# A change to a kernel

A Trainium2 kernel in Tile for eight cores. Each change is traced through the code before it is run; then its result is given, and at the end why.

## The inputs

From the reference program:

~~~python
kernel_name = 'mk_early_fusion_d1_tok_img768_r4_190a8d'
~~~

The reference program's inputs, by name, type and shape, before any split over the cores:

~~~text
x: bfloat16 [32, 3, 96, 96]
txt: bfloat16 [32, 128, 192]
L0_tok_W: bfloat16 [192, 768]
L0_tok_b: bfloat16 [192]
L0_tok_cls_tok: bfloat16 [1, 1, 192]
L0_tok_pos_emb: bfloat16 [1, 37, 192]
L0_attn_W_qkv: bfloat16 [192, 4608]
L0_attn_b_qkv: bfloat16 [4608]
L0_attn_W_proj: bfloat16 [1536, 192]
L0_attn_b_proj: bfloat16 [192]
L0_ffn_gate_w: bfloat16 [8, 192]
L0_ffn_w13: bfloat16 [8, 1024, 192]
L0_ffn_w2: bfloat16 [8, 192, 512]
L0_ffn_norm_w: bfloat16 [8, 192]
~~~

## The kernel

This version passes the check below.

~~~python
import contextlib
import ml_dtypes
import numpy as np
import concourse.bass as bass
import concourse.tile as tile
from concourse import mybir
F32 = mybir.dt.float32
F16 = mybir.dt.float16
BF16 = mybir.dt.bfloat16
AF = mybir.ActivationFunctionType
ALU = mybir.AluOpType
AX = mybir.AxisListType
PSUM = bass.MemoryType.PSUM
DRAM = bass.MemoryType.DRAM
D = 192
T = 165
NI = 37
NX = 128
CAP = 1650.0
ROWS = 8 * T
RSC = float(1.0 / np.sqrt(np.float32(192.0)))
HOLD = 4
def input_shard_spec():
    c8 = ("core_a", "core_b", "hbm")
    return {
        "x": (c8, None, None, None),
        "txt": (c8, None, None),
        "L0_ffn_w13": (c8, None, None),
        "L0_ffn_w2": (c8, None, None),
        "L0_ffn_norm_w": (c8, None),
    }
def kernel(tc, ins, outs):
    nc = tc.nc
    out = outs[0]
    groups = [list(range(8))]
    k = np.arange(128)[:, None]
    m = np.arange(128)[None, :]
    one = np.ones((128, 128))
    selm = np.zeros((128, 4 * NI))
    for c in range(4 * NI):
        selm[c % NI, c] = 1.0
        selm[NI if c % NI == 0 else NI + 1, c] = 1.0
    pmv = np.tile(np.concatenate([np.ones(8), np.zeros(8)])[None, :], (128, 1))
    cst_np = np.concatenate([k == m, k < m, one, (k < NI) * one, (k < 2 * NI) * one, (m >= NI) * one, (m >= 2 * NI) * one,
                             selm, pmv], axis=1).astype(np.float16)
    NCST = cst_np.shape[1]
    cst_d = nc.inline_tensor(cst_np, name="cst16")
    idb_d = nc.inline_tensor(np.eye(128).astype(ml_dtypes.bfloat16), name="cstid")
    with contextlib.ExitStack() as st:
        sm = st.enter_context(tc.tile_pool(name="small", bufs=4))
        cp = st.enter_context(tc.tile_pool(name="const", bufs=1))
        dr = st.enter_context(tc.tile_pool(name="dram", bufs=1, space=DRAM))
        pbig = st.enter_context(tc.tile_pool(name="pbig", bufs=3, space=PSUM))
        pe_ = st.enter_context(tc.tile_pool(name="pe", bufs=2, space=PSUM))
        stw = st.enter_context(contextlib.ExitStack())
        w1 = stw.enter_context(tc.tile_pool(name="work1", bufs=1))
        wk = stw.enter_context(tc.tile_pool(name="work", bufs=2))
        stp = stw.enter_context(contextlib.ExitStack())
        pro = stp.enter_context(tc.tile_pool(name="pro", bufs=1, side="right"))
        def big():
            return pbig.tile([128, 1024], F32, name="big")
        warm = cp.tile([128, 512], BF16, name="warm")
        nc.vector.memset(warm[:], 0.0)
        idb = cp.tile([128, 128], BF16, name="idb")
        nc.sync.dma_start(out=idb[:], in_=idb_d[:, :])
        xs = pro.tile([96, 12, 96], BF16, name="w13d")
        nc.scalar.dma_start(out=xs[:], in_=ins["x"].rearrange("b c y w -> y (b c) w"))
        tokw = pro.tile([128, 1536], BF16, name="w13s")[0:96, :].rearrange("p (i f) -> p i f", i=2)
        nc.sync.dma_start(out=tokw, in_=ins["L0_tok_W"].rearrange("(i e) f -> e i f", e=96))
        txt = pro.tile([NX, 4, D], BF16, name="txt")
        nc.scalar.dma_start(out=txt[:], in_=ins["txt"].rearrange("b t d -> t b d"))
        W = ins["L0_attn_W_qkv"]
        bq = ins["L0_attn_b_qkv"][:].unsqueeze(0)
        wA = [w1.tile([128, 1536], BF16, name=f"wA{c}") for c in range(3)]
        wB = [w1.tile([128, 1536], BF16, name=f"wB{c}") for c in range(3)]
        def wload(c):
            s_ = slice(c * 1536, (c + 1) * 1536)
            nc.sync.dma_start(out=wB[c][0:64, :], in_=W[128:192, s_])
            nc.sync.dma_start(out=wA[c][:], in_=W[0:128, s_])
            nc.gpsimd.dma_start(out=wB[c][127:128, :], in_=bq[:, s_])
        tab = pro.tile([NI + 2, D], BF16, name="tab")
        nc.sync.dma_start(out=tab[0:NI, :], in_=ins["L0_tok_pos_emb"][0])
        nc.scalar.dma_start(out=tab[NI:NI + 1, :], in_=ins["L0_tok_cls_tok"][0])
        nc.scalar.dma_start(out=tab[NI + 1:NI + 2, :], in_=ins["L0_tok_b"][:].unsqueeze(0))
        cst = cp.tile([128, NCST], F16, name="cst")
        nc.sync.dma_start(out=cst[:], in_=cst_d[:, :])
        wload(2)
        wload(1)
        wload(0)
        bproj = w1.tile([128, D], BF16, name="bproj")
        nc.sync.dma_start(out=bproj[:], in_=ins["L0_attn_b_proj"][:].unsqueeze(0).to_broadcast([128, D]))
        w2s = pro.tile([96, 2, 512], BF16, name="w2s")
        nc.sync.dma_start(out=w2s[:], in_=ins["L0_ffn_w2"][0].rearrange("(a p) h -> p a h", p=96))
        nwa = pro.tile([128, 2], BF16, name="nwa")
        nw = ins["L0_ffn_norm_w"][0].unsqueeze(1)
        nc.gpsimd.dma_start(out=nwa[:, 0:1], in_=nw[0:128, :])
        nc.gpsimd.dma_start(out=nwa[0:64, 1:2], in_=nw[128:192, :])
        nc.gpsimd.dma_start(out=nwa[64:128, 1:2], in_=nw[128:192, :])
        gate8 = pro.tile([8, D], BF16, name="gate8")
        nc.gpsimd.dma_start(out=gate8[:], in_=ins["L0_ffn_gate_w"][:, :])
        mhalf = cp.tile([128, 4], F32, name="mhalf")
        nc.vector.memset(mhalf[:], -0.5)
        ebase = cp.tile([128, 4], F32, name="ebase")
        nc.vector.memset(ebase[:], float(np.e))
        pT = w1.tile([96, 2368], BF16, name="pT")[0:48, :].rearrange("p (a b) -> p a b", a=16)
        nc.vector.memset(pT[:, :, 0:4 * NI:NI], 0.0)
        mv1 = cp.tile([128, 6, 2], F32, name="mv1")
        nc.vector.memset(mv1[:], 1.0)
        mv2 = cp.tile([128, 6, 2], F32, name="mv2")
        nc.vector.memset(mv2[:], 1.0)
        a16s = []
        for i in range(2):
            t_ = w1.tile([83, 4, 166], F16, name=f"a16_{i}")
            nc.vector.memset(t_[:, :, 165:166], 0.0)
            a16s.append(t_)
        zT = [cp.tile([128, 3, n_], F16, name=f"zT{n_}") for n_ in (512, 256)]
        nc.gpsimd.memset(zT[0][:, :, 495:512], 0.0)
        nc.gpsimd.memset(zT[1][:, :, 165:256], 0.0)
        idn = cst[:, 0:128]
        selb = pro.tile([NI + 2, 4 * NI], BF16, name="selb")
        def cm_(i, rows, cols):
            return cst[0:rows, i * 128:i * 128 + cols]
        ntok = [NX] * 4 + [3 * NI, NI]
        st.enter_context(tc.manual_schedule(engines={mybir.EngineType.PE, mybir.EngineType.Activation, mybir.EngineType.DVE, mybir.EngineType.Pool}))
        def keep_warm(n):
            wps = big()
            for _ in range(n):
                nc.tensor.matmul(wps[:, 0:512], warm[:, 0:128], warm[:], start=True, stop=True)
        keep_warm(12)
        tr = pro.tile([96, 2, 16, 3, 16], BF16, name="ew1")
        wt = w1.tile([96, 16, D], BF16, name="wp")[0:48]
        xr = pro.tile([96, 4, 6, 48], BF16, name="ew0")
        for b in range(4):
            nc.vector.tensor_copy(xr[:, b].rearrange("y g (c p) -> y g c p", c=3), xs[:, 3 * b:3 * b + 3, :].rearrange("y c (g p) -> y g c p", g=6))
        for i in range(2):
            nc.vector.tensor_copy(tr[:, i], tokw[:, i, :].rearrange("e (c py px) -> e py c px", c=3, py=16))
        def xflip(b, eng):
            pp = pe_.tile([48, 6, 96], BF16, name="pE")
            for gx in range(6):
                nc.tensor.transpose(pp[:, gx, :], xr[:, b, gx, :], idb[0:96, 0:96])
            o0 = b * NI + 1
            eng(pT[:, :, o0:o0 + 36].rearrange("p py (gy gx) -> p py gy gx", gx=6),
                pp[:].rearrange("p gx (gy py) -> p py gy gx", py=16))
        xflip(0, nc.scalar.copy)
        xflip(1, nc.vector.tensor_copy)
        xflip(2, nc.scalar.copy)
        def wflip():
            for i in range(2):
                pp = pbig.tile([48, 16, 128], BF16, name="big")
                for py in range(16):
                    nc.tensor.transpose(pp[:, py, 0:96], tr[:, i, py].rearrange("e c px -> e (c px)"), idb[0:96, 0:96])
                nc.vector.tensor_copy(wt[:, 0:8, i * 96:(i + 1) * 96], pp[:, 0:8, 0:96])
                nc.scalar.copy(wt[:, 8:16, i * 96:(i + 1) * 96], pp[:, 8:16, 0:96])
        hsrc = [txt[:, b, :] for b in range(4)] + [None, None]
        def tokens(i):
            nt = ntok[4 + i]
            c0 = 3 * NI * i
            po = big()
            for c in range(16):
                nc.tensor.matmul(po[0:nt, 0:D], pT[:, c, c0:c0 + nt], wt[:, c, :], start=(c == 0), stop=False)
            nc.tensor.matmul(po[0:nt, 0:D], selb[:, c0:c0 + nt], tab[:], start=False, stop=True)
            h_ = pro.tile([128, D], F32, name=f"himg{i}")
            nc.scalar.copy(h_[0:nt, :], po[0:nt, 0:D])
            hsrc[4 + i] = h_
        def stats(h, nt, mv):
            bs = sm.tile([128, 6], F32, name="bs")
            nc.vector.bn_stats(bs[0:nt, :], h[0:nt, :])
            nc.vector.bn_aggr(mv[0:nt, :], bs[0:nt, :])
        def rsq(dst, src, mu=None, nb=None):
            t_ = sm.tile([128, 4], F32, name="lnt")
            n_ = dst.shape[1]
            nc.gpsimd.tensor_scalar(t_[:, 0:n_], src, 1e-5, None, op0=ALU.add)
            nc.gpsimd.tensor_tensor(dst, t_[:, 0:n_], mhalf[:, 0:n_], op=ALU.pow)
            nc.vector.scalar_tensor_tensor(nb, mu, -1.0, dst, op0=ALU.mult, op1=ALU.mult)
        def hilo(v32, nt, hl):
            nc.vector.tensor_sub(hl[0:nt, 192:256], v32[0:nt, 128:192], hl[0:nt, 128:192])
            nc.vector.tensor_sub(hl[0:nt, 256:384], v32[0:nt, 0:128], hl[0:nt, 0:128])
        def transp(hl, nt):
            pp = pbig.tile([128, 3, 128], F16, name="big")
            for c in range(3):
                nc.tensor.transpose(pp[:, c, 0:nt], hl[0:nt, c * 128:(c + 1) * 128], cm_(0, nt, nt))
            return pp
        hnT = [w1.tile([128, 3, T], F16, name=f"hnT{b}") for b in range(4)]
        hnI = w1.tile([128, 2, 4 * NI], F16, name="hnI")
        hres = [None] * 6
        hls = {}
        def ln1a(i):
            nt = ntok[i]
            h = hsrc[i]
            hn = wk.tile([128, D], F32, name="hn")
            hl = wk.tile([128, 384], F16, name="hl")
            nc.scalar.activation(hl[0:nt, 0:192], h[0:nt, :], AF.Identity, bias=nb1t[0:nt, i:i + 1], scale=rs1[i][0:nt, :])
            nc.vector.tensor_scalar(hn[0:nt, :], h[0:nt, :], mv1[0:nt, i, 0:1], rs1[i][0:nt, :], op0=ALU.subtract, op1=ALU.mult)
            hilo(hn, nt, hl)
            nc.vector.memset(hl[0:nt, 255:256], 1.0)
            hls[i] = hl
        def ln1b(i):
            nt = ntok[i]
            pp = transp(hls[i], nt)
            if i < 4:
                nc.scalar.copy(hnT[i][:, :, NI:T], pp[:, :, 0:nt])
            else:
                c0 = (i - 4) * 3 * NI
                for bl in range(nt // NI):
                    nc.vector.tensor_copy(hnT[(i - 4) * 3 + bl][:, :, 0:NI], pp[:, :, bl * NI:(bl + 1) * NI])
                nc.scalar.copy(hnI[:, :, c0:c0 + nt], pp[:, 0:2, 0:nt])
        def residual(i):
            nt = ntok[i]
            hr = cp.tile([128, D], F32, name=f"hres{i}")
            nc.gpsimd.tensor_tensor(hr[0:nt, :], hsrc[i][0:nt, :], bproj[0:nt, :], op=ALU.add)
            hres[i] = hr
        rs1t = cp.tile([128, 6], F32, name="rs1t")
        nb1t = cp.tile([128, 6], F32, name="nb1t")
        rs1 = [rs1t[:, i:i + 1] for i in range(6)]
        def rsq1(i0, i1):
            rsq(rs1t[:, i0:i1], mv1[:, i0:i1, 1], mv1[:, i0:i1, 0], nb1t[:, i0:i1])
        wpair = [None] * 2
        def dup(c):
            nc.vector.tensor_copy(wB[c][64:127, :], wB[c][0:63, :])
            if c < 2:
                wpair[c] = []
                for i, w_ in enumerate((wA[c], wB[c])):
                    t_ = w1.tile([128, 4, 2, 64], BF16, name=f"wbp{c}{i}")
                    nc.vector.tensor_copy(t_[:].rearrange("p s g d -> p g s d"),
                                          w_[:].rearrange("p (g s d) -> p g s d", g=2, s=4)[:, :, :, 128:192])
                    wpair[c].append(t_)
        vd = [dr.tile([T, 1536], F16, name=f"vd{b}") for b in range(4)]
        vsbs = {}
        def vproj(i, hfs=(0, 1)):
            nt = ntok[i]
            if hfs[0] == 0:
                vsbs[i] = w1.tile([128, 1536], F16, name="vsb")
            vsb = vsbs[i]
            for hf in hfs:
                pv = big()
                for c in range(2):
                    for kt in range(2):
                        lw = hnI[:, kt, (i - 4) * 3 * NI:(i - 4) * 3 * NI + nt] if i >= 4 else hnT[i][:, kt, NI:T]
                        c0 = (hf * 2 + c) * 384
                        nc.tensor.matmul(pv[0:nt, c * 512:c * 512 + 384], lw, (wA, wB)[kt][2][:, c0:c0 + 384], start=(kt == 0), stop=(kt == 1))
                eng = nc.scalar.copy if hf else nc.vector.tensor_copy
                eng(vsb[0:nt, hf * 768:(hf + 1) * 768].rearrange("p (a b) -> p a b", a=2),
                    pv[0:nt, :].rearrange("p (a b) -> p a b", a=2)[:, :, 0:384])
            if hfs[-1] == 0:
                return
            if i < 4:
                nc.sync.dma_start(out=vd[i][NI:T, :], in_=vsb[0:nt, :])
            else:
                for bl in range(nt // NI):
                    nc.sync.dma_start(out=vd[(i - 4) * 3 + bl][0:NI, :], in_=vsb[bl * NI:(bl + 1) * NI, :])
        vt = [None] * 4
        def vload(b):
            rows = vd[b][:].rearrange("t (s d) -> (t s) d", d=D).rearrange("(h r) d -> r h d", r=T)
            v0 = wk.tile([83, 8, D], F16, name="v0")
            v1 = wk.tile([82, 8, D], F16, name="v1")
            nc.sync.dma_start(out=v0[:], in_=rows[0:83])
            nc.sync.dma_start(out=v1[:], in_=rows[83:165])
            vt[b] = (v0, v1)
        def v4(ap, g):
            return ap.rearrange("p (t s) -> p t s", s=8)[:, :, g * 4:g * 4 + 4]
        def qkproj(b, res):
            rhs_h = [hnT[b][:, kt, :] for kt in range(3)]
            qa = [wk.tile([128, ROWS], F16, name=f"qa{i}") for i in range(2)]
            qb = wk.tile([128, ROWS], F16, name="qb")
            ka = [wk.tile([128, ROWS], F16, name=f"ka{i}") for i in range(2)]
            kb = wk.tile([128, ROWS], F16, name="kb")
            res.extend([(qa[0], ka[0]), (qa[0], ka[1]), (qa[1], ka[0]), (qb, kb)])
            pend = []
            def flush():
                for f_ in pend:
                    f_()
                pend.clear()
            def lo_op(out_, pin, hi_):
                pend.append(lambda: nc.vector.tensor_sub(out_, pin, hi_))
            def chunk_a(which, g):
                dst = (qa, ka)[which]
                wk3 = (wA[which], wB[which], wA[which])
                ps = big()
                p4 = ps[:].rearrange("p (s t) -> p s t", s=4)
                for s4 in range(4):
                    c0 = (g * 4 + s4) * D
                    for kt in range(3):
                        nc.tensor.matmul(p4[:, s4, 0:T], wk3[kt][:, c0:c0 + 128], rhs_h[kt], start=(kt == 0), stop=(kt == 2))
                pin = p4[:, :, 0:T].rearrange("p s t -> p t s")
                nc.scalar.activation(v4(dst[0][:], g), pin, AF.Identity)
                flush()
                lo_op(v4(dst[1][:], g), pin, v4(dst[0][:], g))
            def chunk_b(which):
                ps = big()
                p4 = ps[:].rearrange("p (s t) -> p s t", s=4)
                for s4 in range(4):
                    for kt in range(3):
                        lw = wpair[which][kt % 2][:, s4].rearrange("p g d -> p (g d)")
                        nc.tensor.matmul(p4[:, s4, 0:T], lw, rhs_h[kt], start=(kt == 0), stop=(kt == 2))
                hi = (qb, kb)[which]
                flush()
                for g in range(2):
                    pin = p4[g * 64:(g + 1) * 64, :, 0:T].rearrange("p s t -> p t s")
                    (nc.vector.tensor_copy if which and g else nc.scalar.copy)(v4(hi[0:64, :], g), pin)
                    if which == 0:
                        lo_op(v4(qb[64:128, :], g), pin, v4(hi[0:64, :], g))
                if which == 1:
                    nc.gpsimd.tensor_copy(kb[64:128, :], kb[0:64, :])
            chunk_b(1)
            yield
            chunk_a(1, 0)
            yield
            chunk_a(1, 1)
            yield
            chunk_b(0)
            yield
            chunk_a(0, 0)
            yield
            chunk_a(0, 1)
            yield
            flush()
        oT = [None] * 4
        oI = w1.tile([96, 2, 3, 8 * NI], F16, name="oI")
        last_exp = [None]
        class Unit:
            def __init__(self, b, hp, pairs):
                self.b, self.hp, self.pairs = b, hp, pairs
                self.a16 = a16s[hp % 2]
                self.nm = sm.tile([83, 4], F32, name="nm")
                self.ss = sm.tile([83, 4], F32, name="ss")
            def energy(self, ih):
                h = self.hp * 2 + ih
                nm, a16 = self.nm, self.a16
                pE = pe_.tile([83, 2, T], F32, name="pE")
                for j in range(2):
                    q0 = h * T + j * 82
                    for n_, (q_, k_) in enumerate(self.pairs):
                        nc.tensor.matmul(pE[:, j, :], q_[:, q0:q0 + 83], k_[:, h * T:(h + 1) * T], start=(n_ == 0), stop=(n_ == 3))
                nc.vector.tensor_reduce(nm[:, 2 * ih:2 * ih + 2], pE[:], axis=AX.X, op=ALU.max, negate=True)
                for j in range(2):
                    u = 2 * ih + j
                    nc.scalar.activation(a16[:, u, 0:T], pE[:, j, :], AF.Exp, bias=nm[:, u:u + 1], accum_out=self.ss[:, u:u + 1])
            def diag(self):
                rr = sm.tile([83, 4], F32, name="rr")
                nc.vector.reciprocal(rr[:], self.ss[:])
                self.dg = wk.tile([83, 4, 83], F16, name="dg")
                nc.vector.tensor_tensor(self.dg[:], cm_(0, 83, 83).unsqueeze(1).to_broadcast([83, 4, 83]), rr[:].unsqueeze(2).to_broadcast([83, 4, 83]), op=ALU.mult)
            def flip(self):
                pA = big()[0:83, :].rearrange("p (k c) -> p k c", k=2)
                for kt in range(2):
                    for u in range(4):
                        c0 = (u // 2) * T + (u % 2) * 82
                        nc.tensor.matmul(pA[:, kt, c0:c0 + 83], self.a16[:, u, kt * 83:kt * 83 + 83], self.dg[:, u, :], start=True, stop=True)
                self.at = wk.tile([83, 2, 2 * T], F16, name="at")
                nc.scalar.activation(self.at[:], pA[:, :, 0:2 * T], AF.Copy, scale=RSC)
            def av(self):
                b, hp = self.b, self.hp
                pO = big()[0:96, :].rearrange("p (k c) -> p k c", k=2)
                for dh in range(2):
                    for ih in range(2):
                        for kt in range(2):
                            kk = 83 - kt
                            nc.tensor.matmul(pO[:, dh, ih * T:(ih + 1) * T], vt[b][kt][:, hp * 2 + ih, dh * 96:(dh + 1) * 96],
                                             self.at[0:kk, kt, ih * T:(ih + 1) * T], start=(kt == 0), stop=(kt == 1))
                nc.vector.tensor_copy(oT[b][:, :, hp * 2 * T:(hp * 2 + 2) * T], pO[:, :, 0:2 * T])
                if hp == 0 and b < 3:
                    nc.gpsimd.tensor_copy(oI[:, :, b, :], oT[b][:, :, 0:8 * NI])
        slot = {0: 0, 1: 1, 2: 2, 4: 3, 3: 4, 5: 5}
        def proj(i):
            nt = ntok[i]
            pP = big()
            n_ = 0
            for s in range(8):
                for dh in range(2):
                    if i < 4:
                        lw = oT[i][:, dh].rearrange("p (t s) -> p t s", s=8)[:, NI:T, s]
                    elif i == 4:
                        lw = oI[:, dh].rearrange("p b (t s) -> p (b t) s", s=8)[:, :, s]
                    else:
                        lw = oT[3][:, dh].rearrange("p (t s) -> p t s", s=8)[:, 0:NI, s]
                    nc.tensor.matmul(pP[0:nt, 0:D], lw, wp[:, s * 2 + dh, :], start=(n_ == 0), stop=(n_ == 15))
                    n_ += 1
            nc.vector.tensor_add(hres[i][0:nt, :], pP[0:nt, 0:D], hres[i][0:nt, :])
            stats(hres[i], nt, mv2[:, slot[i], :])
        ealls = [cp.tile([128, 8, n_], F16, name=f"eall{n}") for n, n_ in enumerate((1024, 1024, 768))]
        gT = cp.tile([128, 2, 8], BF16, name="gT")
        def experts():
            nwf = pro.tile([128, 2], F32, name="nwf")
            nc.vector.tensor_copy(nwf[:], nwa[:])
            ews = [pro.tile([128, n_], F16, name=f"ew{n}") for n, n_ in enumerate((1024, 1024, 768))]
            for a in range(2):
                ppa = pbig.tile([128, 4, 128], BF16, name="big")
                for c in range(4):
                    nc.tensor.transpose(ppa[:, c, :], w13s[:, a * 4 + c, 0:128], idb[:])
                nc.scalar.activation(ews[0][:, a * 512:(a + 1) * 512], ppa[:].rearrange("p a b -> p (a b)"), AF.Copy, scale=nwf[:, 0:1])
                yield
            pw2 = pbig.tile([128, 4, D], BF16, name="big")
            for j in range(4):
                for a in range(2):
                    nc.tensor.transpose(pw2[:, j, a * 96:(a + 1) * 96], w2s[:, a, j * 128:(j + 1) * 128], idb[0:96, 0:96])
            nc.vector.tensor_copy(ews[2][:], pw2[:].rearrange("p a b -> p (a b)"))
            yield
            w13d = pro.tile([128, 8, 2, 64], BF16, name="w13d")
            for r in range(2):
                nc.gpsimd.tensor_copy(w13d[:, :, r, :], w13s[:, :, 128:192])
            for a in range(2):
                ppb = pbig.tile([128, 4, 128], BF16, name="big")
                for c in range(4):
                    nc.tensor.transpose(ppb[:, c, :], w13d[:, a * 4 + c, :, :].rearrange("p a b -> p (a b)"), idb[:])
                nc.scalar.activation(ews[1][:, a * 512:(a + 1) * 512], ppb[:].rearrange("p a b -> p (a b)"), AF.Copy, scale=nwf[:, 1:2])
                yield
            yield
            for n in (0, 2, 1):
                with tc.collective(replica_groups=groups, shared_outs=[ealls[n][:]], sems=1) as cc:
                    (rs_,) = cc.sems
                    cc.remote_dma_broadcast_einops(ealls[n][:], ews[n][:], remote_sem=rs_, repeat="R p f -> S p R f")
                    cc.wait_inc(rs_, 16, acquire=[ealls[n][:]])
            g8 = pro.tile([8, 2, 128], BF16, name="g8")
            nc.vector.tensor_copy(g8[:, 0, :], gate8[:, 0:128])
            nc.vector.tensor_copy(g8[:, 1, 0:64], gate8[:, 128:192])
            nc.vector.tensor_copy(g8[:, 1, 64:128], gate8[:, 128:192])
            pg = pbig.tile([128, 2, 8], BF16, name="big")
            for a in range(2):
                nc.tensor.transpose(pg[:, a, :], g8[:, a, :], idb[0:8, 0:8])
            nc.vector.tensor_copy(gT[:], pg[:])
        lsc = cp.tile([128, 6], F32, name="lsc")
        zhl = [None] * 6
        sel = cp.tile([128, 6, 8], F16, name="sel")
        wgt = cp.tile([128, 6, 8], F32, name="wgt")
        tiles_of = [(0, 1, 2, 4), (3, 5)]
        def gating(g):
            tl = tiles_of[g]
            n_ = len(tl)
            s0 = slot[tl[0]]
            sl = slice(s0, s0 + n_)
            var = mv2[:, sl, 1]
            rstd = sm.tile([128, 4], F32, name="rstd2")[:, 0:n_]
            nb = sm.tile([128, 4], F32, name="nb2")
            q = sm.tile([128, 4, 4], F32, name="q4")
            q0, q1, q2, q3 = (q[:, c, 0:n_] for c in range(4))
            G = nc.gpsimd
            G.tensor_scalar(q3, var, 1e-5, None, op0=ALU.add)
            G.tensor_tensor(rstd, q3, mhalf[:, 0:n_], op=ALU.pow)
            G.tensor_tensor(q0, rstd, rstd, op=ALU.mult)
            G.tensor_tensor(q0, q0, var, op=ALU.mult)
            G.tensor_scalar(q1, q0, 4.0, 1e-6, op0=ALU.mult, op1=ALU.add)
            G.tensor_tensor(q2, q1, mhalf[:, 0:n_], op=ALU.pow)
            yield
            yield
            yield
            zsc = sm.tile([128, 4], F32, name="zsc")
            nc.vector.scalar_tensor_tensor(zsc[:, 0:n_], q2, 2.0, rstd, op0=ALU.mult, op1=ALU.mult)
            nc.vector.scalar_tensor_tensor(lsc[:, sl], q1, 0.5, q2, op0=ALU.mult, op1=ALU.mult)
            nc.vector.scalar_tensor_tensor(nb[:, 0:n_], mv2[:, sl, 0], -1.0, zsc[:, 0:n_], op0=ALU.mult, op1=ALU.mult)
            for a0 in range(0, n_, 2):
                zz = []
                for a in (a0, a0 + 1):
                    i = tl[a]
                    nt = ntok[i]
                    z = wk.tile([128, D], F32, name="hn")
                    zhl[i] = cp.tile([128, 384], F16, name=f"zhl{i}")
                    nc.scalar.activation(zhl[i][0:nt, 0:192], hres[i][0:nt, :], AF.Identity, bias=nb[0:nt, a:a + 1], scale=zsc[0:nt, a:a + 1])
                    nc.vector.tensor_scalar(z[0:nt, :], hres[i][0:nt, :], mv2[0:nt, s0 + a, 0:1], zsc[0:nt, a:a + 1], op0=ALU.subtract, op1=ALU.mult)
                    zz.append((z, nt, zhl[i]))
                for a_ in zz:
                    hilo(*a_)
                yield
            yield
            if g == 1:
                yield
            for a in range(n_):
                i = tl[a]
                nt = ntok[i]
                pp = transp(zhl[i], nt)
                nc.scalar.copy(zT[g][:, :, a * 128:a * 128 + nt], pp[:, :, 0:nt])
                if a % 2:
                    yield
            if g == 1:
                yield
            pl = big()
            for a in range(n_):
                for kt in range(3):
                    nc.tensor.matmul(pl[:, a * 8:a * 8 + 8], zT[g][:, kt, a * 128:(a + 1) * 128], gT[:, kt % 2, :], start=(kt == 0), stop=(kt == 2))
            yield
            def bc(ap):
                return ap.to_broadcast([128, n_, 8])
            lg = sm.tile([128, 4, 8], F32, name="lg")[:, 0:n_, :]
            nc.vector.tensor_tensor(lg, pl[:, 0:8 * n_].rearrange("p (a e) -> p a e", e=8), bc(lsc[:, sl].unsqueeze(2)), op=ALU.mult)
            m8 = sm.tile([128, 4, 8], F32, name="m8")
            for a in range(n_):
                nc.vector.max(m8[:, a, :], lg[:, a, :])
            nc.vector.tensor_tensor(sel[:, sl, :], lg, bc(m8[:, 0:n_, 1:2]), op=ALU.is_ge)
            dd = sm.tile([128, 4], F32, name="dd")[:, 0:n_]
            nc.vector.tensor_tensor(dd, m8[:, 0:n_, 1], m8[:, 0:n_, 0], op=ALU.subtract)
            ex = sm.tile([128, 4], F32, name="ex")[:, 0:n_]
            if g == 0:
                nc.scalar.activation(ex, dd, AF.Exp)
                last_exp[0] = nc.cur_bb.bb.instructions[-1]
            else:
                nc.gpsimd.tensor_tensor(ex, ebase[:, 0:n_], dd, op=ALU.pow)
            yield
            if g == 1:
                yield
                counts()
                yield
                positions()
                yield
            is1 = sm.tile([128, 4, 8], F32, name="is1")[:, 0:n_, :]
            nc.vector.tensor_tensor(is1, lg, bc(m8[:, 0:n_, 0:1]), op=ALU.is_ge)
            w1_ = sm.tile([128, 4], F32, name="w1")[:, 0:n_]
            w2_ = sm.tile([128, 4], F32, name="w2")[:, 0:n_]
            nc.vector.tensor_scalar(w1_, ex, 1.0, None, op0=ALU.add)
            nc.vector.reciprocal(w1_, w1_)
            nc.vector.tensor_tensor(w2_, w1_, ex, op=ALU.mult)
            nc.vector.tensor_tensor(w1_, w1_, w2_, op=ALU.subtract)
            nc.vector.tensor_tensor(is1, is1, bc(w1_.unsqueeze(2)), op=ALU.mult)
            wg = wgt[:, sl, :]
            nc.vector.tensor_tensor(wg, sel[:, sl, :], bc(w2_.unsqueeze(2)), op=ALU.mult)
            nc.vector.tensor_tensor(wg, wg, is1, op=ALU.add)
            yield
        order = [0, 1, 2, 4, 3, 5]
        cnt = cp.tile([128, 8], F32, name="cnt")
        call = cp.tile([128, 8, 8], F32, name="call")
        posl = cp.tile([128, 6, 8], F32, name="posl")
        msk = cp.tile([128, 8], F32, name="msk")
        cw = cp.tile([128, 6, 8], F32, name="cw")
        pid = nc.vector.partition_id()
        nc.vector.tensor_copy(msk[:], cst[:, bass.ds(NCST - 8 - pid, 8)])
        def counts():
            pc = big()
            for n_, i in enumerate(order):
                nc.tensor.matmul(pc[:, 0:8], cm_(2, ntok[i], 128), sel[0:ntok[i], slot[i], :], start=(n_ == 0), stop=(n_ == 5))
            nc.vector.tensor_copy(cnt[:], pc[:, 0:8])
            with tc.collective(replica_groups=groups, shared_outs=[call[:]], sems=1) as cc:
                (rs_,) = cc.sems
                cc.remote_dma_broadcast_einops(call[:], cnt[:], remote_sem=rs_, repeat="R p f -> S p R f")
                cc.wait_inc(rs_, 16, acquire=[call[:]])
        def positions():
            pl_ = big()
            for i in order:
                if i < 3:
                    terms = [(2, b2) for b2 in range(i)] + [(1, i), ((3, 4, 2)[i], 4)]
                elif i == 4:
                    terms = [(5, 0), (6, 1), (1, 4)]
                elif i == 3:
                    terms = [(2, 0), (2, 1), (2, 2), (2, 4), (2, 5), (1, 3)]
                else:
                    terms = [(2, 0), (2, 1), (2, 2), (2, 4), (1, 5)]
                sl = slot[i] * 8
                for n_, (ci, src) in enumerate(terms):
                    kk = ntok[src]
                    nc.tensor.matmul(pl_[:, sl:sl + 8], cm_(ci, kk, 128), sel[0:kk, slot[src], :], start=(n_ == 0), stop=(n_ == len(terms) - 1))
            nc.vector.tensor_copy(posl[:], pl_[:, 0:48].rearrange("p (a e) -> p a e", e=8))
        def combine_weights():
            cmk = cp.tile([128, 8, 8], F32, name="cmk")
            nc.vector.tensor_mul(cmk[:], call[:], msk[:].unsqueeze(2).to_broadcast([128, 8, 8]))
            off = cp.tile([128, 8], F32, name="off")
            nc.vector.tensor_reduce(off[:], cmk[:].rearrange("p r e -> p e r"), axis=AX.X, op=ALU.add)
            nc.vector.tensor_tensor(posl[:], posl[:], off[:].unsqueeze(1).to_broadcast([128, 6, 8]), op=ALU.add)
            nc.vector.scalar_tensor_tensor(cw[:], posl[:], CAP, wgt[:], op0=ALU.is_lt, op1=ALU.mult)
            sx = cp.tile([128, 6], F32, name="sx")
            nc.vector.tensor_reduce(sx[:], cw[:], axis=AX.X, op=ALU.add)
            nc.vector.tensor_tensor(sx[:], sx[:], lsc[:], op=ALU.mult)
            for i in order:
                nt = ntok[i]
                nc.vector.scalar_tensor_tensor(hres[i][0:nt, :], zhl[i][0:nt, 0:192], sx[0:nt, slot[i]:slot[i] + 1], hres[i][0:nt, :], op0=ALU.mult, op1=ALU.add)
        def step(*gens):
            for g_ in gens:
                next(g_, None)
        stats(hsrc[0], 128, mv1[:, 0, :])
        wflip()
        rsq1(0, 1)
        nc.vector.tensor_copy(selb[:], cst[0:NI + 2, 896:896 + 4 * NI])
        ln1a(0)
        ln1b(0)
        tokens(0)
        wp = w1.tile([96, 16, D], BF16, name="wp")
        nc.sync.dma_start(out=wp[:], in_=ins["L0_attn_W_proj"].rearrange("(a p) d -> p a d", p=96))
        w13s = pro.tile([128, 8, D], BF16, name="w13s")
        nc.sync.dma_start(out=w13s[:], in_=ins["L0_ffn_w13"][0].rearrange("(a p) d -> p a d", p=128))
        dup(2)
        for i in range(1, 4):
            stats(hsrc[i], 128, mv1[:, i, :])
        vproj(0, (0,))
        stats(hsrc[4], ntok[4], mv1[:, 4, :])
        rsq1(4, 5)
        ln1a(4)
        vproj(0, (1,))
        keep_warm(4)
        dup(1)
        ln1b(4)
        dup(0)
        rsq1(1, 4)
        allpairs = [[], [], [], []]
        for _ in qkproj(0, allpairs[0]):
            pass
        ln1a(1)
        vproj(4)
        vload(0)
        ln1b(1)
        xflip(3, nc.scalar.copy)
        ex_ = experts()
        gate0 = gating(0)
        gate1 = gating(1)
        prev = None
        for b in range(4):
            oT[b] = wk.tile([96, 2, ROWS], F16, name="oT")
            nq = qkproj(b + 1, allpairs[b + 1]) if b < 3 else None
            for hp in range(4):
                un = Unit(b, hp, allpairs[b])
                un.energy(0)
                if b < 3:
                    if hp == 0:
                        vproj(b + 1, (0,))
                    else:
                        step(nq)
                if prev is not None:
                    prev.flip()
                un.energy(1)
                if b < 3:
                    if hp == 0:
                        residual(b)
                        vproj(b + 1, (1,))
                        vload(b + 1) if b < 2 else None
                    else:
                        step(nq)
                elif hp >= 2:
                    step(gate0)
                un.diag()
                if prev is not None:
                    prev.av()
                if b == 3:
                    if hp == 0:
                        residual(4)
                        residual(3)
                        residual(5)
                        proj(2)
                        proj(4)
                    step(gate0)
                elif hp == 1 and b > 0:
                    proj(b - 1)
                if b == 0:
                    if hp == 1:
                        tokens(1)
                    elif hp == 2:
                        stats(hsrc[5], NI, mv1[:, 5, :])
                        rsq1(5, 6)
                        ln1a(2)
                    elif hp == 3:
                        ln1b(2)
                if b == 1:
                    if hp == 2:
                        ln1a(3)
                        ln1a(5)
                    elif hp == 3:
                        ln1b(3)
                        ln1b(5)
                if (b == 0 and hp > 0) or b == 1:
                    step(ex_)
                if b == 2 and hp == 1:
                    vproj(5)
                    vload(3)
                prev = un
            if nq is not None:
                for _ in nq:
                    pass
        step(ex_)
        stp.close()
        fp = st.enter_context(tc.tile_pool(name="ffn", bufs=2, side="right", reuse_waits="tile"))
        f1 = st.enter_context(tc.tile_pool(name="ffn1", bufs=1, side="right", reuse_waits="tile"))
        ov = out.rearrange("(r b) t d -> b t r d", b=4)
        mines = []
        held_ops = []
        def accumulate(g, e, a0, src):
            tl = tiles_of[g]
            for a in (a0, a0 + 1):
                i = tl[a]
                nt = ntok[i]
                dst = hres[i][0:nt, :] if e < 7 else mines[g][0:nt, a, :]
                nc.vector.scalar_tensor_tensor(dst, src[0:nt, a - a0, :], cw[0:nt, slot[i], e:e + 1], hres[i][0:nt, :], op0=ALU.mult, op1=ALU.add)
        acc2 = {}
        def held_add(g, e, a0, src):
            tl = tiles_of[g]
            for a in (a0, a0 + 1):
                i = tl[a]
                nt = ntok[i]
                sc = cw[0:nt, slot[i], e:e + 1]
                if e == 0:
                    acc2[i] = f1.tile([128, D], F32, name=f"acc{i}")
                    nc.scalar.activation(acc2[i][0:nt, :], src[0:nt, a - a0, :], AF.Copy, scale=sc)
                else:
                    tm = fp.tile([128, D], F32, name="tm")
                    nc.scalar.activation(tm[0:nt, :], src[0:nt, a - a0, :], AF.Copy, scale=sc)
                    nc.gpsimd.tensor_tensor(acc2[i][0:nt, :], acc2[i][0:nt, :], tm[0:nt, :], op=ALU.add)
        def gu_step(g, e, j, act):
            N = (495, 165)[g]
            ps = big()
            for gu in range(2):
                for kt in range(2):
                    c0 = gu * 512 + j * 128
                    nc.tensor.matmul(ps[:, gu * 512:gu * 512 + N], ealls[kt][:, e, c0:c0 + 128], zT[g][:, kt, 0:N], start=(kt == 0), stop=(kt == 1))
            sg = fp.tile([128, N], F16, name="sg")
            nc.scalar.activation(sg[:], ps[:, 0:N], AF.Silu)
            nc.vector.tensor_mul(act[:, j, :], sg[:], ps[:, 512:512 + N])
        def down(g, e, act):
            tl = tiles_of[g]
            nl = len(tl)
            for a0 in range(0, nl, 2):
                pm_ = pe_.tile([128, 2, D], F32, name="pE")
                for a in (a0, a0 + 1):
                    nt = ntok[tl[a]]
                    for j in range(4):
                        nc.tensor.matmul(pm_[0:nt, a - a0, :], act[:, j, a * 128:a * 128 + nt], ealls[2][:, e, j * D:(j + 1) * D], start=(j == 0), stop=(j == 3))
                if g == 0 and e < HOLD:
                    m16 = f1.tile([128, 2, D], F16, name=f"m16_{e}_{a0}")
                    if a0 + 2 == nl:
                        nt = ntok[tl[a0 + 1]]
                        nc.scalar.copy(m16[:, 0, :], pm_[:, 0, :])
                        nc.scalar.copy(m16[0:nt, 1, :], pm_[0:nt, 1, :])
                    else:
                        nc.scalar.copy(m16[:], pm_[:])
                    held_ops.append((g, e, a0, m16))
                else:
                    accumulate(g, e, a0, pm_)
        every = [None, None]
        def gather(g):
            nl = len(tiles_of[g])
            with tc.collective(replica_groups=groups, shared_outs=[every[g][:]], sems=1) as cc:
                (rs_,) = cc.sems
                cc.remote_dma_broadcast_einops(every[g][:].rearrange("p r a d -> p r (a d)"), mines[g][:].rearrange("p a d -> p (a d)"), remote_sem=rs_, repeat="R p f -> S p R f")
                cc.wait_inc(rs_, 16, acquire=[every[g][:]])
            for bl in range(nl - 1):
                b = 3 * g + bl
                nc.sync.dma_start(out=ov[b, NI:T], in_=every[g][:, :, bl, :])
                nc.sync.dma_start(out=ov[b, 0:NI], in_=every[g][bl * NI:(bl + 1) * NI, :, nl - 1, :])
        def ffn():
            last = None
            for g in range(2):
                for e in range(8):
                    act = fp.tile([128, 4, (495, 165)[g]], F16, name="act")
                    for j in range(4):
                        gu_step(g, e, j, act)
                        if j == 1 and last is not None:
                            down(*last)
                            if last[:2] == (0, 7):
                                gather(0)
                        if g == 0 and e == HOLD and j == 0:
                            combine_weights()
                        if g == 0 and e >= HOLD and held_ops and (e, j) > (HOLD, 0):
                            held_add(*held_ops.pop(0))
                        if g == 0 and e == 7 and j == 2:
                            for i in tiles_of[0]:
                                nt = ntok[i]
                                nc.vector.tensor_add(hres[i][0:nt, :], hres[i][0:nt, :], acc2[i][0:nt, :])
                        yield
                    last = (g, e, act)
            down(*last)
            gather(1)
        while True:
            try:
                next(gate0)
            except StopIteration:
                break
        prev.flip()
        ffn_ = ffn()
        step(ffn_, ffn_)
        prev.av()
        step(ffn_)
        proj(5)
        proj(3)
        step(ffn_, gate1)
        for n_ in range(12):
            step(ffn_, gate1)
        for _ in gate1:
            pass
        stw.close()
        f2 = st.enter_context(tc.tile_pool(name="ffn2", bufs=1))
        for g2 in range(2):
            nl2 = len(tiles_of[g2])
            mines.append(f2.tile([128, nl2, D], BF16, name=f"mine{g2}"))
            nc.gpsimd.memset(mines[g2][:, nl2 - 1, :], 0.0)
            every[g2] = f2.tile([128, 8, nl2, D], BF16, name=f"every{g2}")
        for _ in ffn_:
            pass
~~~

## The check

Each version is built for the chip and then run in the instruction-level simulator with its race detector on. The run must end, and the outputs must be finite and agree with the reference within bounds. A version can fail by a data race, a semaphore race, a deadlock, NaN or inf, wrong values, a read of memory that it has not written, or a refusal by the build. The simulator fills memory that was never written with NaN and refuses most reads of bytes that still belong to an earlier tile. Tile gives a tile its slot at its first write; tiles of one tag take their slots in the order in which the code first writes them, while other ready work may be reordered; a deadlock over slots is found when the kernel is built.

## Change 1, to the kernel above

~~~diff
--- before.py
+++ after.py
@@ -258,6 +258,7 @@
             vt[b] = (v0, v1)
         def v4(ap, g):
             return ap.rearrange("p (t s) -> p t s", s=8)[:, :, g * 4:g * 4 + 4]
+        pend = []
         def qkproj(b, res):
             rhs_h = [hnT[b][:, kt, :] for kt in range(3)]
             qa = [wk.tile([128, ROWS], F16, name=f"qa{i}") for i in range(2)]
@@ -265,7 +266,6 @@
             ka = [wk.tile([128, ROWS], F16, name=f"ka{i}") for i in range(2)]
             kb = wk.tile([128, ROWS], F16, name="kb")
             res.extend([(qa[0], ka[0]), (qa[0], ka[1]), (qa[1], ka[0]), (qb, kb)])
-            pend = []
             def flush():
                 for f_ in pend:
                     f_()
@@ -312,8 +312,8 @@
             chunk_a(0, 0)
             yield
             chunk_a(0, 1)
-            yield
             flush()
+            yield
         oT = [None] * 4
         oI = w1.tile([96, 2, 3, 8 * NI], F16, name="oI")
         last_exp = [None]
@@ -339,7 +339,7 @@
                 rr = sm.tile([83, 4], F32, name="rr")
                 nc.vector.reciprocal(rr[:], self.ss[:])
                 self.dg = wk.tile([83, 4, 83], F16, name="dg")
-                nc.vector.tensor_tensor(self.dg[:], cm_(0, 83, 83).unsqueeze(1).to_broadcast([83, 4, 83]), rr[:].unsqueeze(2).to_broadcast([83, 4, 83]), op=ALU.mult)
+                nc.gpsimd.tensor_tensor(self.dg[:], cm_(0, 83, 83).unsqueeze(1).to_broadcast([83, 4, 83]), rr[:].unsqueeze(2).to_broadcast([83, 4, 83]), op=ALU.mult)
             def flip(self):
                 pA = big()[0:83, :].rearrange("p (k c) -> p k c", k=2)
                 for kt in range(2):
@@ -567,8 +567,8 @@
         rsq1(0, 1)
         nc.vector.tensor_copy(selb[:], cst[0:NI + 2, 896:896 + 4 * NI])
         ln1a(0)
+        tokens(0)
         ln1b(0)
-        tokens(0)
         wp = w1.tile([96, 16, D], BF16, name="wp")
         nc.sync.dma_start(out=wp[:], in_=ins["L0_attn_W_proj"].rearrange("(a p) d -> p a d", p=96))
         w13s = pro.tile([128, 8, D], BF16, name="w13s")
@@ -611,14 +611,20 @@
                         step(nq)
                 if prev is not None:
                     prev.flip()
+                if b == 3 and hp == 3:
+                    step(gate0)
                 un.energy(1)
                 if b < 3:
                     if hp == 0:
                         residual(b)
+                    if hp == 3:
+                        step(nq)
                         vproj(b + 1, (1,))
-                        vload(b + 1) if b < 2 else None
+                        vload(b + 1)
                     else:
                         step(nq)
+                elif hp == 1:
+                    step(gate0, gate0)
                 elif hp >= 2:
                     step(gate0)
                 un.diag()
@@ -632,33 +638,32 @@
                         proj(2)
                         proj(4)
                     step(gate0)
+                    if hp == 2:
+                        step(gate0)
                 elif hp == 1 and b > 0:
                     proj(b - 1)
                 if b == 0:
                     if hp == 1:
                         tokens(1)
                     elif hp == 2:
+                        ln1a(2)
                         stats(hsrc[5], NI, mv1[:, 5, :])
                         rsq1(5, 6)
-                        ln1a(2)
                     elif hp == 3:
                         ln1b(2)
                 if b == 1:
-                    if hp == 2:
+                    if hp == 0:
+                        ln1a(5)
+                    elif hp == 1:
+                        ln1b(5)
+                    elif hp == 2:
                         ln1a(3)
-                        ln1a(5)
                     elif hp == 3:
                         ln1b(3)
-                        ln1b(5)
+                        vproj(5)
                 if (b == 0 and hp > 0) or b == 1:
                     step(ex_)
-                if b == 2 and hp == 1:
-                    vproj(5)
-                    vload(3)
                 prev = un
-            if nq is not None:
-                for _ in nq:
-                    pass
         step(ex_)
         stp.close()
         fp = st.enter_context(tc.tile_pool(name="ffn", bufs=2, side="right", reuse_waits="tile"))
@@ -756,9 +761,10 @@
                 next(gate0)
             except StopIteration:
                 break
+        ffn_ = ffn()
+        step(ffn_)
         prev.flip()
-        ffn_ = ffn()
-        step(ffn_, ffn_)
+        step(ffn_)
         prev.av()
         step(ffn_)
         proj(5)
~~~

### Trace

1. Hunks in order:
   - `pend` moves from inside `qkproj` to the enclosing scope.
   - The closing `flush()` now precedes the last `yield`.
   - `diag` writes `dg` on Pool instead of DVE.
   - `tokens(0)` precedes `ln1b(0)`.
   - In the loop, `nq` is stepped from hp 0. `vproj(b + 1, (1,))` and `vload(b + 1)` move to hp 3, and `vload` now covers b = 2.
   - `gate0` gets more steps.
   - `ln1a(2)`, `ln1a(5)` and `ln1b(5)` move. `vproj(5)` goes to b = 1 hp 3, and the separate `vload(3)` and the `nq` drain go.
   - One `ffn_` step precedes `prev.flip()`.
   - Tags touched: big, vsb, v0/v1, qa/ka/qb/kb, dg, hl/hn, vd.

2. Does one shared `pend` mix two batches? Each generator ends with `chunk_a(0, 1)` and then `flush()`. `flush` runs every closure and then does `pend.clear()`. `qkproj(0)` is exhausted before the loop, so the list is empty when the next generator starts. The first chunk, `chunk_b(1)`, calls `flush()` on an empty list and appends nothing, since `lo_op` needs `which == 0` there. Batches cannot mix.

3. Is the generator finished without the drain? `qkproj` has 6 chunks and 6 yields. Steps for b < 3 are one at hp 0 (the `else: step(nq)`), two at hp 1, two at hp 2 and two at hp 3, or 7. Chunk by chunk: hp 0 gives `chunk_b(1)`; hp 1 `chunk_a(1,0)` and `chunk_a(1,1)`; hp 2 `chunk_b(0)` and `chunk_a(0,0)`; hp 3 first gives `chunk_a(0,1)` with its flush. The seventh call only ends the generator, and `next(g_, None)` absorbs that. `allpairs[b+1]` is filled at hp 0, and all its tiles are written before `Unit(b+1, 0).energy(0)`.

4. Inputs of the earlier `chunk_b(1)` at hp 0. For b = 0, `hnT[1]` comes from `ln1b(4)` (columns 0:37) and `ln1b(1)`, both before the loop, and `dup(1)` and `dup(0)` have built `wpair`. For b = 1, `ln1b(2)` ran at b = 0 hp 3. For b = 2, `hnT[3]` has columns 37:165 from `ln1b(3)` at b = 1 hp 3 and 0:37 from `ln1b(5)` at b = 1 hp 1. The slots of qa, qb, ka and kb are two per tag: batch b+1 takes those of b-1, last read by `Unit(b-1, 3).energy(1)`, issued in the previous batch. All are written and free.

5. The PSUM tag big has three slots, and a pending `ps` stays live until the next flush. Could PE stall for a slot whose reader lies behind it? A chunk leaves one pending `ps`. The next chunk opens a second, and `flush()` frees the first. Everything in between (flip, av, proj, tokens, `ln1b(5)`, the experts tiles) reads its tile before the next one opens. In b = 0 hp 1, `chunk_a(1,0)` is pending, flip opens and drains one, then `chunk_a(1,1)` opens one and flushes. Two are live at most among three, and slots come from whichever is free. After hp 3 nothing is pending. In b = 3 only `pl` of `gating(0)` stays open over a yield; av cycles through the others. No cycle arises.

6. `vsb` has one slot (`w1`, bufs 1). Now its tile is half written from hp 0 to hp 3. Does another `vproj` claim it meanwhile? For b = 0 and b = 2 there is no other call. For b = 1, `vproj(2, (1,))` and its store come first in hp 3, and `vproj(5)` is called later in that hp after `ln1b(3)`. `vproj(3, (0,))` at b = 2 hp 0 follows `vproj(5)`. The tile order matches the use order, so the slot passes on only after each store.

7. `vload(3)` at b = 2 hp 3 reads `vd[3]`. Rows 0:37 come from `vproj(5)` at b = 1 hp 3, where `(i - 4) * 3 + bl` = 3; rows 37:165 from `vproj(3, (1,))` just before. `vproj(5)` reads `hnI` columns 111:148, which `ln1b(5)` wrote at hp 1. `vload(2)` has rows 0:37 from `vproj(4)`. The v0/v1 slots for b+1 were those of b-1, last read by `prev.av()` at b hp 0. First use of `vt[b+1]` is `av` at batch b+1 hp 1. Every row has a writer issued first.

8. `diag` on Pool: operands are `cst` (F16, SBUF), `rr` (F32, SBUF) and `dg` (F16, SBUF). The Trainium skill's PSUM page bars GpSimd from PSUM; none is here. Mixed input dtypes on Pool already occur in `residual` (F32 with BF16). `rr` is written by DVE's `reciprocal`, and the scheduler's tile dependency adds the wait; `dg` is read by `flip` one hp later, with two slots. Could Pool be stuck in front of a `dg`? The collectives of `experts` come at b = 1 hp 3, after that hp's `diag`, and their `ews` were written in earlier steps. Each core reaches its send without needing a later Pool instruction. The port sharing with DVE costs time only.

9. Token and LN moves. `tokens(0)` reads `pT`, `wt`, `selb` and `tab`, all written before; `ln1b(0)` reads only `hls[0]`. `wp` shares the slot of `wt`, whose last reader, `tokens(1)`, stays at b = 0 hp 1; `proj(0)` first needs `wp` at b = 1 hp 1. `ln1a(2)` needs `rsq1(1, 4)`, done before the loop. `ln1a(5)` follows `rsq1(5, 6)`. With hl at two slots, the a/b pairs never overlap beyond one.

10. `gate0` step by step:
    - b = 3 hp 0: the Pool chain, after `proj(2)` and `proj(4)` have filled slots 0 to 3 of `mv2`.
    - hp 1: three steps, two empty yields and then the pair a0 = 0.
    - hp 2: the pair a0 = 2, the bare yield, then the transposes of a = 0, 1.
    - hp 3: transposes of a = 2, 3 before `energy(1)`, then `pl`, then `lg`, `sel` and `ex`.
    - The loop after the batch runs the weights.

    `pl` reads `gT`, written by the seventh `step(ex_)` at b = 1 hp 3 (3 steps in b = 0 plus 4). zT columns 495:512 were zeroed at the start.

11. `ffn_` earlier: the first `gu_step` reads `ealls` and `zT[0]`, both complete. The count before `prev.av()` is still two, so gate1's pairing is unchanged; `proj(5)` and `proj(3)` still follow `av`.

12. Weighing: no fault was found. The riskiest new access is the pending `lo_op` PSUM read of the last chunk with the drain removed; `flush()` right after `chunk_a(0, 1)` closes it at hp 3, before any energy of the next batch. Next is the long-lived single `vsb`, closed by `vproj(5)` standing after `vproj(b + 1, (1,))`. The forecast is a pass.

Verdict before the run: it passes the check (chance of passing: 88 in 100).

### Result

The version passed the check.

## Why change 1 passed

A near version deadlocked:

~~~text
concourse.bass_interp.DeadlockException: Deadlock detected!
Tile vsb_1500 (needed by I-1506, InstTensorCopy from kernel.py::242) is waiting for a slot of tag 'vsb' (without tag= or offset=, a tile's tag is its name) of pool 'work1' (bufs=1); all of that tag's slots are held by vsb_1330.
Tile big_1528 (needed by I-1529, InstMatmult from kernel.py::294) is waiting for a slot of tag 'big' (without tag= or offset=, a tile's tag is its name) of pool 'pbig' (bufs=3); all of that tag's slots are held by big_1449, big_1501, big_1507.
If the tiles on a line above must be live at the same time, raise bufs= for their tag or give some of them another tag.
[cut]
~~~

From that version to this one:

~~~diff
--- before.py
+++ after.py
@@ -661,8 +661,7 @@
                     elif hp == 3:
                         ln1b(3)
+                        vproj(5)
                 if (b == 0 and hp > 0) or b == 1:
                     step(ex_)
-                if b == 2 and hp == 1:
-                    vproj(5)
                 prev = un
         step(ex_)
~~~

The place that could most easily break is the single slot of tag `vsb` (`w1`, bufs=1). The change opens `vsbs[b+1]` at hp 0 with `vproj(b + 1, (0,))` and fills its second half and stores it only at hp 3 with `vproj(b + 1, (1,))`. Any other `vproj` called between those two lines asks for the same slot.

The near version kept `vproj(5)` under `if b == 2 and hp == 1:`, inside that span. The message shows it: vsb_1500, needed by I-1506, waits for the slot held by vsb_1330, which a count of the tiles and instructions back from vsb_1500 makes the half-filled tile of `vproj(3, (0,))`. Its release needs `vproj(3, (1,))`, written two hp later. That call needs `big` tiles after big_1528, and big_1528 finds all three slots held. By the same count the holders are the pending `ps` of `chunk_a(1, 1)` (big_1449), whose flush stands on DVE behind I-1506, and the two `pv` tiles of `vproj(5)` (big_1501, big_1507), whose copies need vsb_1500.

Here `vproj(5)` stands at b = 1 hp 3 after `vproj(2, (1,))` and before `vproj(3, (0,))`, so each tile ends before the next begins. The kernel before the change also had `vproj(5)` at b = 2 hp 1, protected because `vproj(b + 1, (1,))` closed the tile at hp 0.

The rule is Tile's slot release, shown by the message and by the code's order.

On a chip. No chip run of this version is shown, and a pass in the simulator leaves that open.

The trace in hindsight. The forecast was right. Step 6 decided it: it asked whether another `vproj` claims the slot between the halves, and placed `vproj(5)` outside that span. Step 12 ranked that risk second, behind `pend`; the near version's run shows it was the live one.

Step 5's "A chunk leaves one pending `ps`" is false: `chunk_b(1)` appends no closure, and the new final `flush()` clears `chunk_a(0, 1)`, so four of the six leave one. Step 10's "after `proj(2)` and `proj(4)` have filled slots 0 to 3" is false: they fill slots 2 and 3; `proj(0)` and `proj(1)` filled 0 and 1 at hp 1 of b = 1 and b = 2. Step 9's "`ln1b(0)` reads only `hls[0]`" is false too, without consequence: `transp` also reads the identity in `cst`, which is loaded before.

The result settles, for the simulator, the doubts over `dg` on Pool and the earlier steps of `gate0`.

To carry over. When a change splits the writes of a tile in a one-slot tag over a longer span of a loop under `manual_schedule`, list every other call that takes that tag with a write on an ordered engine and check that none falls between the first write and the last read.
